# A change to a kernel

A Trainium2 kernel in Tile for eight cores. Each change is traced through the code before it is run; then its result is given, and at the end why.

## The inputs

From the reference program:

~~~python
kernel_name = 'mk_seq_postln_d1_jaxref_r4_711e97'
~~~

The reference program's inputs, by name, type and shape, before any split over the cores:

~~~text
L0_attn_x: bfloat16 [2, 2048, 256]
L0_attn_Wq: bfloat16 [256, 512]
L0_attn_Wk: bfloat16 [256, 512]
L0_attn_Wv: bfloat16 [256, 256]
L0_attn_Wo: bfloat16 [256, 256]
L0_attn_lambda_q1: bfloat16 [16]
L0_attn_lambda_k1: bfloat16 [16]
L0_attn_lambda_q2: bfloat16 [16]
L0_attn_lambda_k2: bfloat16 [16]
L0_attn_gamma: bfloat16 [256]
L0_attn_beta: bfloat16 [256]
L0_ffn_rn_g: bfloat16 [256]
L0_ffn_rn_b: bfloat16 [256]
L0_ffn_router_w: bfloat16 [8, 256]
L0_ffn_router_b: bfloat16 [8]
L0_ffn_ln_g: bfloat16 [8, 256]
L0_ffn_ln_b: bfloat16 [8, 256]
L0_ffn_w1: bfloat16 [8, 256, 1024]
L0_ffn_b1: bfloat16 [8, 1024]
L0_ffn_w2: bfloat16 [8, 1024, 256]
L0_ffn_b2: bfloat16 [8, 256]
~~~

## The kernel

This version passes the check below.

~~~python
import math
import numpy as np
import concourse.bass as bass
import concourse.tile as tile
from concourse import mybir
F32 = mybir.dt.float32
BF = mybir.dt.bfloat16
I32 = mybir.dt.int32
U32 = mybir.dt.uint32
ALU = mybir.AluOpType
ACT = mybir.ActivationFunctionType
AX = mybir.AxisListType
PSUM = bass.MemoryType.PSUM
N_CORES = 8
B, S, D, H, E, I = 2, 2048, 256, 16, 8, 1024
HD = 16
QN = 512
NB = 4
KT = 16
CH = 3
EPS = 1e-5
LAMBDA_INIT = 0.8 - 0.6 * math.exp(-0.3 * 11)
def input_shard_spec():
    return {"L0_attn_x": ("core_a", None, None)}
def kernel(tc: tile.TileContext, ins: dict, outs: list) -> None:
    nc = tc.nc
    x = ins["L0_attn_x"]
    out = outs[0]
    g = {k.replace("L0_attn_", "").replace("L0_ffn_", ""): v for k, v in ins.items()}
    mask_np = np.zeros((128, 2), np.float32)
    for p in range(128):
        mask_np[p, (p // 16) % 2] = 1.0
    mask_d = nc.inline_tensor(mask_np, name="mask_c")
    sel_np = np.zeros((E, E, 128), np.float32)
    for e in range(E):
        sel_np[e, e, :] = 1.0 / 256.0
    sel_d = nc.inline_tensor(sel_np, name="sel_c")
    ind_np = np.zeros((128, 8), np.float32)
    for p in range(128):
        ind_np[p, p // 16] = 1.0
    ind_d = nc.inline_tensor(ind_np, name="ind_c")
    iota_d = nc.inline_tensor(np.tile(np.arange(8, dtype=np.float32), (128, 1)), name="iota_c")
    from contextlib import ExitStack
    with ExitStack() as st:
        cp = st.enter_context(tc.tile_pool(name="const", bufs=1))
        wp = st.enter_context(tc.tile_pool(name="work", bufs=2))
        pp = st.enter_context(tc.tile_pool(name="probs", bufs=4))
        psb = st.enter_context(tc.tile_pool(name="psb", bufs=1, space=PSUM))
        psa = st.enter_context(tc.tile_pool(name="psa", bufs=1, space=PSUM))
        psm = st.enter_context(tc.tile_pool(name="psm", bufs=1, space=PSUM))
        early = ExitStack()
        ep = early.enter_context(tc.tile_pool(name="early", bufs=1))
        ew = early.enter_context(tc.tile_pool(name="earlyw", bufs=4))
        bigc = [0]
        BANK = 2048
        def big(nm):
            o = bigc[0] % 2 * CH
            bigc[0] += 1
            return psb.tile([128, CH * 512], F32, name=nm, tag=f"big{o}", offset=o * BANK)
        def small(nm, nb):
            o = bigc[0] % 2 * CH
            if nb == 1:
                o += 2
            return psb.tile([128, nb * 512], F32, name=nm, tag=f"sm{o}", offset=o * BANK)
        def misc(shape, dt=F32, nm="misc"):
            return psm.tile(shape, dt, name=nm, tag="misc")
        def load_w(nm, cols, eng, pool):
            t = pool.tile([128, 2, cols], BF, name="w_" + nm)
            eng.dma_start(out=t[:], in_=g[nm][:, :].rearrange("(k p) c -> p k c", p=128))
            return t
        wk = load_w("Wk", 512, nc.scalar, ep)
        mask = cp.tile([128, 2], F32, name="mask")
        nc.scalar.dma_start(out=mask[:], in_=mask_d[:, :])
        wz = cp.tile([128, 512], BF, name="wz")
        nc.vector.memset(wz[:], 0.5)
        pid = nc.sync.partition_id()
        xg = []
        for j in range(4):
            t = ep.tile([128, 4, D], BF, name=f"xg{j}")
            off = ((pid + j) % 4) * 512
            nc.sync.dma_start(out=t[:], in_=x[0, bass.ds(off, 512), :].rearrange("(t p) d -> p t d", p=128))
            xg.append(t)
            if j == 0:
                wq = load_w("Wq", 512, nc.sync, ep)
                wv = load_w("Wv", 256, nc.sync, ep)
        identf = cp.tile([128, 128], F32, name="identf")
        nc.gpsimd.memset(identf[:], 0.0)
        nc.gpsimd.affine_select(out=identf[:], in_=identf[:], pattern=[[-1, 128]], compare_op=ALU.not_equal, fill=1.0, base=0, channel_multiplier=1)
        ident = cp.tile([128, 128], BF, name="ident")
        nc.vector.tensor_copy(out=ident[:], in_=identf[:])
        V = [cp.tile([128, 4, H, HD + 1], BF, name=f"v{j}") for j in range(4)]
        for j in range(4):
            nc.gpsimd.memset(V[j][:, :, :, HD:HD + 1], 1.0)
        ones = cp.tile([128, 128], BF, name="ones")
        nc.gpsimd.memset(ones[:], 1.0)
        nhalf = cp.tile([128, 2], F32, name="nhalf")
        nc.gpsimd.memset(nhalf[:], -0.5)
        econ = cp.tile([128, 1], F32, name="econ")
        nc.gpsimd.memset(econ[:], math.e)
        lam_in = cp.tile([128, 4, HD], BF, name="lam_in")
        for i, nm in enumerate(["lambda_q1", "lambda_k1", "lambda_q2", "lambda_k2"]):
            nc.sync.dma_start(out=lam_in[:, i, :], in_=g[nm][None, :].broadcast_to([128, HD]))
        ind = cp.tile([128, 8], BF, name="ind")
        nc.gpsimd.dma_start(out=ind[:], in_=ind_d[:, :])
        bet = cp.tile([128, D], BF, name="bet")
        nc.sync.dma_start(out=bet[:], in_=g["beta"][None, :].broadcast_to([128, D]))
        prm = cp.tile([32, D], BF, name="prm")
        nc.gpsimd.memset(prm[:], 0.0)
        nc.sync.dma_start(out=prm[0:8, :], in_=g["ln_g"][:, :])
        nc.sync.dma_start(out=prm[8:16, :], in_=g["ln_b"][:, :])
        nc.sync.dma_start(out=prm[16:24, :], in_=g["router_w"][:, :])
        nc.sync.dma_start(out=prm[24:25, :], in_=g["rn_g"][None, :])
        nc.sync.dma_start(out=prm[25:26, :], in_=g["rn_b"][None, :])
        gam = cp.tile([128, D], BF, name="gam")
        nc.sync.dma_start(out=gam[:], in_=g["gamma"][None, :].broadcast_to([128, D]))
        rb = cp.tile([128, E], BF, name="rb")
        nc.sync.dma_start(out=rb[:], in_=g["router_b"][None, :].broadcast_to([128, E]))
        wo = load_w("Wo", 256, nc.sync, cp)
        iota = cp.tile([128, 8], F32, name="iota")
        nc.sync.dma_start(out=iota[:], in_=iota_d[:, :])
        b1 = cp.tile([E, I], BF, name="b1")
        nc.sync.dma_start(out=b1[:], in_=g["b1"][:, :])
        sel = cp.tile([E, E, 128], BF, name="sel")
        nc.gpsimd.dma_start(out=sel[:], in_=sel_d[:, :, :])
        b2 = cp.tile([E, D], BF, name="b2")
        nc.sync.dma_start(out=b2[:], in_=g["b2"][:, :])
        w1 = []
        w2 = []
        for e in range(E):
            t = cp.tile([128, 2, I], BF, name=f"w1_{e}")
            nc.sync.dma_start(out=t[:], in_=g["w1"][e].rearrange("(k p) c -> p k c", p=128))
            w1.append(t)
        for e in range(E):
            t = cp.tile([128, 8, D], BF, name=f"w2_{e}")
            nc.sync.dma_start(out=t[:], in_=g["w2"][e].rearrange("(i p) d -> p i d", p=128))
            w2.append(t)
        xT = [ep.tile([128, 2, 512], BF, name=f"xT{j}") for j in range(4)]
        xb = cp.tile([128, NB, D], F32, name="xb")
        KTt = [[cp.tile([128, 512], BF, name=f"kt{m}_{j}") for j in range(4)] for m in range(4)]
        QZ = [cp.tile([128, 2, QN], BF, name=f"qz{m}") for m in range(4)]
        def transpose_x(j, split=False):
            ps = misc([128, 2, 512], BF, "xt_ps")
            for t in range(4):
                for k in range(2):
                    nc.tensor.transpose(ps[:, k, t * 128:(t + 1) * 128], xg[j][:, t, k * 128:(k + 1) * 128], ident[:])
            nc.vector.tensor_copy(out=xT[j][:], in_=ps[:])
        def q_mm(ps, m, c0, c1):
            for k in range(2):
                nc.tensor.matmul(ps, lhsT=wq[:, k, m * 128:(m + 1) * 128], rhs=xT[0][:, k, c0:c1], start=(k == 0), stop=(k == 1))
        def q_proj(m, c0, c1, ps):
            q_mm(ps, m, c0, c1)
            for s in range(2):
                nc.vector.tensor_scalar(out=QZ[m][:, s, c0:c1], in0=ps, scalar1=mask[:, s:s + 1], scalar2=None, op0=ALU.mult)
        def k_proj(ps, m, j, eng=None):
            for k in range(2):
                nc.tensor.matmul(ps, lhsT=wk[:, k, m * 128:(m + 1) * 128], rhs=xT[j][:, k, :], start=(k == 0), stop=(k == 1))
            if eng is None:
                nc.vector.tensor_copy(out=KTt[m][j][:], in_=ps)
            else:
                nc.scalar.copy(out=KTt[m][j][:], in_=ps)
        def v_proj(ps, j, h, act=False):
            for t in range(2):
                for k in range(2):
                    nc.tensor.matmul(ps[:, t * 256:(t + 1) * 256], lhsT=xT[j][:, k, (2 * h + t) * 128:(2 * h + t + 1) * 128], rhs=wv[:, k, :],
                                     start=(k == 0 and t == 0), stop=(k == 1), skip_group_check=True)
            dst = V[j][:, 2 * h:2 * h + 2, :, 0:HD]
            src = ps.rearrange("p (t h d) -> p t h d", t=2, h=H)
            if act:
                nc.scalar.copy(out=dst, in_=src)
            else:
                nc.vector.tensor_copy(out=dst, in_=src)
        ET = mybir.EngineType
        st.enter_context(tc.manual_schedule(engines={ET.PE, ET.Activation, ET.DVE}))
        def warm(ps, n):
            for _ in range(n):
                nc.tensor.matmul(ps, lhsT=wz[:, 0:128], rhs=wz[:], start=True, stop=True, skip_group_check=True)
        wps = psa.tile([128, 512], F32, name="acc")
        warm(wps[:], 9)
        transpose_x(0)
        k_proj(big("k0_ps")[:, 0:512], 0, 0, eng="act")
        q_proj(0, 0, 128, wps[:, 0:128])
        def startup_piece(ci, ps):
            if ci == 0:
                v_proj(ps, 0, 0)
                transpose_x(1)
            elif ci == 1:
                v_proj(ps, 0, 1)
            elif ci == 2:
                k_proj(ps, 0, 1)
                transpose_x(2)
            elif ci == 3:
                v_proj(ps, 1, 0)
            elif ci == 4:
                v_proj(ps, 1, 1)
            elif ci == 5:
                k_proj(ps, 0, 2)
                transpose_x(3)
            elif ci == 6:
                v_proj(ps, 2, 0)
            elif ci == 7:
                v_proj(ps, 2, 1)
            elif ci == 8:
                k_proj(ps, 0, 3)
            elif ci == 9:
                v_proj(ps, 3, 0)
            elif ci == 10:
                v_proj(ps, 3, 1)
            elif ci == 11:
                q_proj(0, 128, 512, ps[:, 0:384])
            elif ci == 12:
                q_proj(1, 0, 512, ps)
        nlam = cp.tile([128, 1], F32, name="nlam")
        def lam_fn():
            prod = wp.tile([128, 2, HD], F32, name="lprod")
            lsum = wp.tile([128, 2], F32, name="lsum")
            lv = lam_in[:].rearrange("p (a b) d -> p a b d", a=2)
            nc.vector.tensor_tensor(out=prod[:], in0=lv[:, :, 0, :], in1=lv[:, :, 1, :], op=ALU.mult)
            nc.vector.tensor_reduce(out=lsum[:], in_=prod[:], axis=AX.X, op=ALU.add)
            nc.scalar.activation(out=lsum[:], in_=lsum[:], func=ACT.Exp)
            nc.vector.tensor_tensor(out=nlam[:], in0=lsum[:, 1:2], in1=lsum[:, 0:1], op=ALU.subtract)
            nc.vector.tensor_scalar(out=nlam[:], in0=nlam[:], scalar1=-LAMBDA_INIT, scalar2=None, op0=ALU.add)
        prmT = cp.tile([128, 2, 32], F32, name="prmT")
        dgb = cp.tile([128, 2, E], F32, name="dgb")
        rwT = cp.tile([128, 2, E], F32, name="rwT")
        rbias = cp.tile([128, E], F32, name="rbias")
        hold = {}
        def prep_params():
            ps = misc([128, 2, 32], BF, "prm_ps")
            for k in range(2):
                nc.tensor.transpose(ps[:, k, :], prm[:, k * 128:(k + 1) * 128], ident[0:32, 0:32])
            nc.vector.tensor_copy(out=prmT[:], in_=ps[:])
            nc.vector.tensor_tensor(out=dgb[:], in0=prmT[:, :, 8:16], in1=prmT[:, :, 0:8], op=ALU.subtract)
            nc.vector.tensor_scalar(out=dgb[:], in0=dgb[:], scalar1=1.0 / 256.0, scalar2=None, op0=ALU.mult)
            for k in range(2):
                nc.vector.tensor_scalar(out=rwT[:, k, :], in0=prmT[:, k, 16:24], scalar1=prmT[:, k, 24:25], scalar2=None, op0=ALU.mult)
            for k in range(2):
                bb = wp.tile([128, 128], F32, name="rnb_b")
                nc.vector.tensor_scalar(out=bb[:], in0=ones[:], scalar1=prmT[:, k, 25:26], scalar2=None, op0=ALU.mult)
                hold["rnb", k] = bb
        def prep_params2():
            ps = misc([128, E], F32, "rb_ps")
            for k in range(2):
                nc.tensor.matmul(ps[:], lhsT=hold["rnb", k][:], rhs=prmT[:, k, 16:24], start=(k == 0), stop=(k == 1))
            nc.vector.tensor_tensor(out=rbias[:], in0=ps[:], in1=rb[:], op=ALU.add)
            for b in range(NB):
                nc.gpsimd.tensor_tensor(out=xb[:, b, :], in0=xg[0][:, b, :], in1=bet[:], op=ALU.add)
        def prep_w1a(e):
            for k in range(2):
                bb = wp.tile([128, 128], BF, name=f"dgb_b{k}")
                nc.vector.tensor_scalar(out=bb[:], in0=ones[:], scalar1=dgb[:, k, e:e + 1], scalar2=None, op0=ALU.mult)
                hold["dgb", e, k] = bb
        def prep_w1(e, h):
            ps = misc([128, 512], F32, "beta_ps")
            for k in range(2):
                bb = hold["dgb", e, k]
                nc.tensor.matmul(ps[:], lhsT=bb[:], rhs=w1[e][:, k, h * 512:(h + 1) * 512], start=(k == 0), stop=False)
            nc.tensor.matmul(ps[:], lhsT=sel[:, e, :], rhs=b1[:, h * 512:(h + 1) * 512], start=False, stop=True)
            for k in range(2):
                sl = w1[e][:, k, h * 512:(h + 1) * 512]
                nc.vector.scalar_tensor_tensor(out=sl, in0=sl, scalar=prmT[:, k, e:e + 1], in1=ps[:], op0=ALU.mult, op1=ALU.add)
        def rsqrt(v, n):
            y = wp.tile([128, n], F32, name=f"rs_o{n}")
            nc.gpsimd.tensor_tensor(out=y[:], in0=v, in1=nhalf[:, 0:n], op=ALU.pow)
            return y[:]
        def stats(src):
            s6 = wp.tile([128, 6], F32, name="bn6")
            mv = wp.tile([128, 2], F32, name="bn2")
            nc.vector.bn_stats(out=s6[:], in_=src)
            nc.vector.bn_aggr(out=mv[:], in_=s6[:])
            return mv
        asb = [cp.tile([128, D], BF, name=f"asb{b}") for b in range(NB)]
        def finalize(b, m, acc):
            asv = wp.tile([128, 136], F32, name="asv")
            nc.vector.tensor_copy(out=asv[:], in_=acc[:, 0:136])
            av = asv[:].rearrange("p (u c) -> p u c", u=8)
            rec = wp.tile([128, 4, 2], F32, name="rec")
            nc.vector.reciprocal(out=rec[:].rearrange("p a b -> p (a b)"), in_=av[:, :, HD])
            nc.vector.tensor_scalar(out=rec[:, :, 1], in0=rec[:, :, 1], scalar1=nlam[:, 0:1], scalar2=None, op0=ALU.mult)
            tmp = wp.tile([128, 4, 2, HD], F32, name="atmp")
            nc.vector.tensor_tensor(out=tmp[:].rearrange("p a b d -> p (a b) d"), in0=av[:, :, 0:HD],
                                    in1=rec[:].rearrange("p a b -> p (a b)").unsqueeze(2).broadcast_to([128, 8, HD]), op=ALU.mult)
            nc.vector.tensor_tensor(out=asb[b][:, m * 64:(m + 1) * 64].rearrange("p (a d) -> p a d", a=4),
                                    in0=tmp[:, :, 0, :], in1=tmp[:, :, 1, :], op=ALU.add)
        GROUPS = [(0, 1), (2,), (3,)]
        GOF = {0: (0, 0), 1: (0, 1), 2: (1, 0), 3: (2, 0)}
        xnT = [cp.tile([128, 2, 128 * len(gr)], BF, name=f"xnT{i}") for i, gr in enumerate(GROUPS)]
        comb = [cp.tile([128, E], F32, name=f"comb{b}") for b in range(NB)]
        yac = [cp.tile([128, D], F32, name=f"yac{b}") for b in range(NB)]
        yout = [cp.tile([128, D], BF, name=f"yout{b}") for b in range(NB)]
        aslow = [cp.tile([128, D], BF, name=f"aslow{b}") for b in range(NB)]
        for b in range(NB):
            nc.gpsimd.memset(aslow[b][:], 0.0)
        red = cp.tile([8, 4, 8], F32, name="red")
        flag = cp.tile([128, 1], I32, name="flag")
        LIM = (4.0 * 60.0) ** 2
        def g_sq(m, j):
            srcs = [KTt[m][j][:]] if j < 4 else [QZ[m][:, s, :] for s in range(2)]
            for i, src in enumerate(srcs):
                sq = ew.tile([128, 512], BF, name="ksq")
                nc.gpsimd.tensor_tensor(out=sq[:], in0=src, in1=src, op=ALU.mult)
                hold["sq", m, j, i] = sq
        def g_sq2(m, j):
            ps = misc([8, 512], F32, "sq_ps")
            n = 1 if j < 4 else 2
            for i in range(n):
                nc.tensor.matmul(ps[:], lhsT=ind[:], rhs=hold["sq", m, j, i][:], start=(i == 0), stop=(i == n - 1))
            nc.vector.tensor_reduce(out=red[:, m, j:j + 1], in_=ps[:], axis=AX.X, op=ALU.max)
        def g_flag():
            bd = wp.tile([8, 4], F32, name="g_bd")
            nc.vector.tensor_reduce(out=bd[:], in_=red[:, :, 0:4], axis=AX.X, op=ALU.max)
            nc.vector.tensor_tensor(out=bd[:], in0=bd[:], in1=red[:, :, 4], op=ALU.mult)
            nc.vector.tensor_scalar(out=bd[:], in0=bd[:], scalar1=LIM, scalar2=None, op0=ALU.is_le)
            ok = wp.tile([8, 1], F32, name="g_ok")
            nc.vector.tensor_reduce(out=ok[:], in_=bd[:], axis=AX.X, op=ALU.min)
            nc.vector.tensor_scalar(out=ok[:], in0=ok[:], scalar1=-1.0, scalar2=1.0, op0=ALU.mult, op1=ALU.add)
            un = wp.tile([8, 128], BF, name="g_un")
            nc.vector.tensor_scalar(out=un[:], in0=ones[0:8, :], scalar1=ok[:, 0:1], scalar2=None, op0=ALU.mult)
            ps = misc([128, 1], F32, "fl_ps")
            nc.tensor.matmul(ps[:], lhsT=un[:], rhs=ones[0:8, 0:1], start=True, stop=True)
            nc.vector.tensor_copy(out=flag[:], in_=ps[:])
        def slow_head(ps, pt, b, m, hh, s, t0):
            rows = slice(32 * hh, 32 * hh + 32)
            h = m * 4 + hh
            qs = QZ[m][rows, s, b * 128:(b + 1) * 128]
            mx = wp.tile([128, 4], F32, name="sl_mx")
            for j in range(4):
                nc.tensor.matmul(ps[:, 0:512], lhsT=qs, rhs=KTt[m][j][rows, :], start=True, stop=True)
                nc.vector.tensor_reduce(out=mx[:, j:j + 1], in_=ps[:, 0:512], axis=AX.X, op=ALU.max)
            nm = wp.tile([128, 1], F32, name="sl_nm")
            nc.vector.tensor_reduce(out=nm[:], in_=mx[:], axis=AX.X, op=ALU.max)
            nc.vector.tensor_scalar(out=nm[:], in0=nm[:], scalar1=-0.25, scalar2=None, op0=ALU.mult)
            o = ps[:, 1024:1024 + HD + 1]
            for j in range(4):
                nc.tensor.matmul(ps[:, 0:512], lhsT=qs, rhs=KTt[m][j][rows, :], start=True, stop=True)
                p = wp.tile([128, 512], BF, name="sl_p")
                nc.scalar.activation(out=p[:], in_=ps[:, 0:512], func=ACT.Exp, scale=0.25, bias=nm[:, 0:1])
                for t in range(4):
                    nc.tensor.transpose(pt[:, t * 128:(t + 1) * 128], p[:, t * 128:(t + 1) * 128], ident[:])
                pT = wp.tile([128, 512], BF, name="sl_pT")
                nc.vector.tensor_copy(out=pT[:], in_=pt[:])
                for t in range(4):
                    nc.tensor.matmul(o, lhsT=pT[:, t * 128:(t + 1) * 128], rhs=V[j][:, t, h, :], start=(j == 0 and t == 0), stop=(j == 3 and t == 3))
            r = wp.tile([128, 1], F32, name="sl_r")
            nc.vector.reciprocal(out=r[:], in_=ps[:, 1024 + HD:1024 + HD + 1])
            if s == 0:
                nc.vector.tensor_scalar(out=t0[:], in0=ps[:, 1024:1024 + HD], scalar1=r[:, 0:1], scalar2=None, op0=ALU.mult)
            else:
                nc.vector.tensor_scalar(out=r[:], in0=r[:], scalar1=nlam[:, 0:1], scalar2=None, op0=ALU.mult)
                nc.vector.scalar_tensor_tensor(out=aslow[b][:, h * HD:(h + 1) * HD], in0=ps[:, 1024:1024 + HD], scalar=r[:, 0:1], in1=t0[:],
                                               op0=ALU.mult, op1=ALU.add)
        def g_if():
            fv = nc.values_load(flag[0:1, 0:1], engines=[ET.PE, ET.Activation, ET.DVE])
            ps = big("sl_ps")
            pt = misc([128, 512], BF, "sl_pt")
            with tc.If(fv > 0):
                for b in range(NB):
                    for m in range(4):
                        for hh in range(4):
                            t0 = wp.tile([128, HD], F32, name="sl_t0")
                            for s in range(2):
                                slow_head(ps, pt, b, m, hh, s, t0)
        T = {}
        def p0(b):
            nc.vector.copy_predicated(out=asb[b][:], mask=flag[:].broadcast_to([128, D]), data=aslow[b][:])
            ps = misc([128, 2, 128], BF, "at_ps")
            for k in range(2):
                nc.tensor.transpose(ps[:, k, :], asb[b][:, k * 128:(k + 1) * 128], ident[:])
            aT = wp.tile([128, 2, 128], BF, name="aT")
            nc.vector.tensor_copy(out=aT[:], in_=ps[:])
            T[b] = [aT]
        def p1(b):
            aT, = T[b]
            ps = misc([128, D], F32, "wo_ps")
            for k in range(2):
                nc.tensor.matmul(ps[:], lhsT=aT[:, k, :], rhs=wo[:, k, :], start=(k == 0), stop=(k == 1))
            mv = stats(ps[:])
            ve = wp.tile([128, 1], F32, name="ve")
            nc.vector.tensor_scalar(out=ve[:], in0=mv[:, 1:2], scalar1=EPS, scalar2=None, op0=ALU.add)
            r = rsqrt(ve[:], 1)
            t = wp.tile([128, D], F32, name="ln_t")
            nc.vector.scalar_tensor_tensor(out=t[:], in0=ps[:], scalar=mv[:, 0:1], in1=gam[:], op0=ALU.subtract, op1=ALU.mult)
            y = wp.tile([128, D], F32, name="ln_y")
            nc.vector.scalar_tensor_tensor(out=y[:], in0=t[:], scalar=r, in1=xb[:, b, :], op0=ALU.mult, op1=ALU.add)
            mv = stats(y[:])
            vv = wp.tile([128, 2], F32, name="vv")
            nc.vector.tensor_scalar(out=vv[:, 0:1], in0=mv[:, 1:2], scalar1=1.0 + EPS, scalar2=EPS * EPS, op0=ALU.mult, op1=ALU.add)
            nc.vector.tensor_scalar(out=vv[:, 1:2], in0=mv[:, 1:2], scalar1=EPS, scalar2=None, op0=ALU.add)
            r = rsqrt(vv[:], 2)
            xn = wp.tile([128, D], F32, name="xn")
            nc.vector.tensor_scalar(out=xn[:], in0=y[:], scalar1=mv[:, 0:1], scalar2=r[:, 0:1], op0=ALU.subtract, op1=ALU.mult)
            hid = wp.tile([128, D], F32, name="hid")
            nc.gpsimd.tensor_scalar(out=hid[:], in0=y[:], scalar1=mv[:, 0:1], scalar2=r[:, 1:2], op0=ALU.subtract, op1=ALU.mult)
            T[b] = [xn, hid]
        def p2(b):
            xn, hid = T[b]
            gi, go = GOF[b]
            ps = misc([128, 2, 128], F32, "xn_ps")
            for k in range(2):
                nc.tensor.transpose(ps[:, k, :], xn[:, k * 128:(k + 1) * 128], identf[:])
            nc.vector.tensor_scalar(out=xnT[gi][:, :, go * 128:(go + 1) * 128], in0=ps[:], scalar1=1.0, scalar2=None, op0=ALU.add)
            xnf = wp.tile([128, 2, 128], F32, name="xnf")
            nc.vector.tensor_copy(out=xnf[:], in_=ps[:])
            T[b] = [xnf, hid]
        def p3(b):
            xnf, hid = T[b]
            ps = misc([128, E], F32, "lg_ps")
            for k in range(2):
                nc.tensor.matmul(ps[:], lhsT=xnf[:, k, :], rhs=rwT[:, k, :], start=(k == 0), stop=(k == 1))
            lg = wp.tile([128, E], F32, name="lg")
            nc.vector.tensor_tensor(out=lg[:], in0=ps[:], in1=rbias[:], op=ALU.add)
            mx = wp.tile([128, 8], F32, name="mx")
            nc.vector.max(out=mx[:], in_=lg[:])
            ww = wp.tile([128, 2], F32, name="ww")
            nc.vector.tensor_tensor(out=ww[:, 1:2], in0=mx[:, 1:2], in1=mx[:, 0:1], op=ALU.subtract)
            nc.gpsimd.tensor_tensor(out=ww[:, 1:2], in0=econ[:], in1=ww[:, 1:2], op=ALU.pow)
            ix = wp.tile([128, 8], U32, name="ix")
            nc.vector.max_index(out=ix[:], in_max=mx[:], in_values=lg[:])
            ixf = wp.tile([128, 8], F32, name="ixf")
            nc.vector.tensor_copy(out=ixf[:], in_=ix[:])
            T[b] = [hid, ww, ixf]
        def p4(b):
            hid, ww, ixf = T[b]
            nc.vector.tensor_scalar(out=ww[:, 0:1], in0=ww[:, 1:2], scalar1=1.0, scalar2=None, op0=ALU.add)
            nc.vector.reciprocal(out=ww[:, 0:1], in_=ww[:, 0:1])
            nc.vector.tensor_tensor(out=ww[:, 1:2], in0=ww[:, 1:2], in1=ww[:, 0:1], op=ALU.mult)
            c2 = wp.tile([128, 8], F32, name="c2")
            nc.vector.tensor_scalar(out=comb[b][:], in0=iota[:], scalar1=ixf[:, 0:1], scalar2=ww[:, 0:1], op0=ALU.is_equal, op1=ALU.mult)
            nc.vector.tensor_scalar(out=c2[:], in0=iota[:], scalar1=ixf[:, 1:2], scalar2=ww[:, 1:2], op0=ALU.is_equal, op1=ALU.mult)
            nc.vector.tensor_tensor(out=comb[b][:], in0=comb[b][:], in1=c2[:], op=ALU.add)
            cb = wp.tile([128, E], BF, name="cb")
            nc.vector.tensor_copy(out=cb[:], in_=comb[b][:])
            T[b] = [hid, cb]
        def p5(b):
            hid, cb = T[b]
            ps = misc([E, 128], BF, "ct_ps")
            nc.tensor.transpose(ps[:], cb[:], ident[:])
            cT = wp.tile([E, 128], BF, name="cT")
            nc.vector.tensor_copy(out=cT[:], in_=ps[:])
            T[b] = [hid, cT]
        def p6(b):
            hid, cT = T[b]
            ps = misc([128, D], F32, "b2_ps")
            nc.tensor.matmul(ps[:], lhsT=cT[:], rhs=b2[:], start=True, stop=True)
            nc.vector.tensor_tensor(out=yac[b][:], in0=ps[:], in1=hid[:], op=ALU.add)
        POST = [(p0, 0), (p1, 1), (p2, 5), (p3, 6), (p4, 8), (p5, 9), (p6, 10)]
        hg = {}
        def g1(gi, c0):
            w = 128 * len(GROUPS[gi])
            per = CH * 512 // w
            pb = 512 // w
            c1 = min(64, c0 + per)
            if gi == 0 and c0 == 0:
                early.close()
                hg["pool"] = st.enter_context(tc.tile_pool(name="hgp", bufs=1))
                hg[0] = hg["pool"].tile([128, 64, 256], BF, name="hG", tag="hG")
            if gi == 1 and c0 == 0:
                hg[1] = hg[2] = hg["pool"].tile([128, 64, 256], BF, name="hG2", tag="hG")
            G = hg[gi][:, :, 0:256] if gi == 0 else hg[gi][:].rearrange("p c (u t) -> p (c u) t", u=2)[:, (gi - 1) * 64:gi * 64, :]
            ps = big("g1_ps")
            for c in range(c0, c1):
                e, i = divmod(c, 8)
                for k in range(2):
                    nc.tensor.matmul(ps[:, (c - c0) * w:(c - c0 + 1) * w], lhsT=w1[e][:, k, i * 128:(i + 1) * 128],
                                     rhs=xnT[gi][:, k, :], start=(k == 0 and (c - c0) % pb == 0), stop=(k == 1), skip_group_check=True)
            nc.scalar.activation(out=G[:, c0:c1, :].rearrange("p c t -> p (c t)"), in_=ps[:, 0:(c1 - c0) * w], func=ACT.Gelu)
            return c1
        def g1_all(gi):
            c = 0
            while c < 64:
                c = g1(gi, c)
        g2ps = {}
        def g2(b, e, half, alt=False):
            gi, go = GOF[b]
            G = hg[gi]
            if half == 0:
                g2ps[b, e] = psa.tile([128, 512], F32, name="acc")[:, 0:D] if alt else misc([128, D], F32, "g2_ps")[:]
            ps = g2ps[b, e]
            for i in range(4 * half, 4 * half + 4):
                c = e * 8 + i
                lh = G[:, c, go * 128:(go + 1) * 128] if gi == 0 else G[:].rearrange("p c (u t) -> p (c u) t", u=2)[:, (gi - 1) * 64 + c, :]
                nc.tensor.matmul(ps, lhsT=lh, rhs=w2[e][:, i, :], start=(i == 0), stop=(i == 7))
            if half == 1:
                nc.vector.scalar_tensor_tensor(out=yac[b][:], in0=ps, scalar=comb[b][:, e:e + 1], in1=yac[b][:], op0=ALU.mult, op1=ALU.add)
        from concourse.kernels.custom_comms.mesh import tile_mesh_allgather_device
        of = out[:, :, :].rearrange("n s d -> (n s) d").rearrange("(r b p) d -> p r b d", p=128, b=NB)
        def final(b):
            mv = stats(yac[b][:])
            ve = wp.tile([128, 1], F32, name="ve2")
            nc.vector.tensor_scalar(out=ve[:], in0=mv[:, 1:2], scalar1=EPS, scalar2=None, op0=ALU.add)
            r = rsqrt(ve[:], 1)
            nc.vector.tensor_scalar(out=yout[b][:], in0=yac[b][:], scalar1=mv[:, 0:1], scalar2=r, op0=ALU.subtract, op1=ALU.mult)
            ev = wp.tile([128, N_CORES, D], BF, name="every")
            tile_mesh_allgather_device(tc, ev[:], yout[b][:], "R p f -> S p R f", replica_groups=[list(range(N_CORES))])
            nc.sync.dma_start(out=of[:, :, b, :], in_=ev[:])
        banks = [(b, m, kp, hh) for b in range(NB) for m in range(4) for kp in range(KT // 2) for hh in range(4)]
        NST = 32
        chunks = [banks[i:i + 2] for i in range(0, NST, 2)] + [banks[i:i + CH] for i in range(NST, len(banks), CH)]
        accs = {}
        def qk(ci):
            st2 = ci * 2 < NST
            ps = small("s_ps", 2) if st2 else big("s_ps")
            pc = None
            if st2:
                pc = small("pc_ps", 1)
                bigc[0] += 1
            else:
                warm(ps[:, 0:512], 1)
            for r in range(2):
                for j, (b, m, kp, hh) in enumerate(chunks[ci]):
                    kt = 2 * kp + r
                    rows = slice(32 * hh, 32 * hh + 32)
                    nc.tensor.matmul(ps[:, j * 512 + r * 256:j * 512 + r * 256 + 256],
                                     lhsT=KTt[m][kt // 4][rows, (kt % 4) * 128:(kt % 4 + 1) * 128],
                                     rhs=QZ[m][rows, :, b * 128:(b + 1) * 128], start=True, stop=True, skip_group_check=True)
            if st2:
                startup_piece(ci, pc[:])
            return ps
        def exp(ci, ps):
            n = len(chunks[ci]) * 512
            p = pp.tile([128, CH * 512], BF, name="p_sb")
            nc.scalar.activation(out=p[:, 0:n], in_=ps[:, 0:n], func=ACT.Exp, scale=0.25)
            return p
        def av(ci, p):
            for j, (b, m, kp, hh) in enumerate(chunks[ci]):
                if (b, m) not in accs:
                    accs[(b, m)] = psa.tile([128, 512], F32, name="acc")
                acc = accs[(b, m)]
                h = m * 4 + hh
                for r in range(2):
                    kt = 2 * kp + r
                    for s in range(2):
                        u = 2 * hh + s
                        o = j * 512 + r * 256 + s * 128
                        nc.tensor.matmul(acc[:, u * 17:(u + 1) * 17], lhsT=p[:, o:o + 128],
                                         rhs=V[kt // 4][:, kt % 4, h, :], start=(kt == 0 and u == 0), stop=(kt == KT - 1), skip_group_check=True)
                if kp == KT // 2 - 1 and hh == 3:
                    finalize(b, m, acc)
        work = {}
        def at(ci, fn, *a):
            work.setdefault(ci, []).append((fn, a))
        def k_late(m, j):
            k_proj(misc([128, 512], F32, "k_ps")[:], m, j)
        def q_late(m):
            q_proj(m, 0, 512, misc([128, 512], F32, "q_ps")[:])
        n0 = NST // 2
        at(12, lam_fn)
        for j in range(4):
            at(9 + j, k_late, 1, j)
        for m in range(2, 4):
            base = n0 + int((m - 2) * 32 / CH)
            at(base + 1, q_late, m)
            for j in range(4):
                at(base + 2 + 2 * j, k_late, m, j)
        for i in range(20):
            at(14 + (i * 7) // 5, g_sq, i // 5, i % 5)
            at(16 + (i * 7) // 5, g_sq2, i // 5, i % 5)
        at(44, g_flag)
        at(46, g_if)
        at(26, prep_params)
        at(28, prep_params2)
        for e in range(E):
            at(47 + e * 5, prep_w1a, e)
            for h in range(2):
                at(49 + e * 5 + h * 2, prep_w1, e, h)
        def fin_ci(b):
            return n0 + -(-((b + 1) * 128 - NST) // CH) + 1
        for b in range(NB - 1):
            for fn, d in POST:
                at(fin_ci(b) + d, fn, b)
        pre = {fin_ci(1) + 7: [(g1_all, (0,))]}
        for e in range(E):
            for h in range(4):
                at(fin_ci(1) + 11 + e * 4 + h, g2, h // 2, e, h % 2)
        at(fin_ci(1) + 12 + 32, final, 0)
        at(fin_ci(1) + 14 + 32, final, 1)
        n = len(chunks)
        pend = []
        s_ps = qk(0)
        for ci in range(n):
            p = exp(ci, s_ps)
            pend.append((ci, p))
            if ci in pre:
                av(*pend.pop(0))
                for fn, a in pre[ci]:
                    fn(*a)
            if ci + 1 < n:
                s_ps = qk(ci + 1)
            if len(pend) > 1:
                av(*pend.pop(0))
            for fn, a in work.pop(ci, []):
                fn(*a)
        L = NB - 1
        c = g1(1, 0)
        for pr in pend:
            av(*pr)
        for ci in sorted(work):
            for fn, a in work[ci]:
                fn(*a)
        c = g1(1, c)
        p0(L)
        c = g1(1, c)
        p1(L)
        while c < 64:
            c = g1(1, c)
        g2(2, 0, 0, alt=True)
        g2(2, 0, 1)
        g2(2, 1, 0)
        g2(2, 1, 1)
        p2(L)
        c = g1(2, 0)
        p3(L)
        p4(L)
        c = g1(2, c)
        g2(2, 2, 0, alt=True)
        g2(2, 2, 1)
        p5(L)
        g2(2, 3, 0, alt=True)
        g2(2, 3, 1)
        p6(L)
        jobs = [(2, e) for e in range(4, E)] + [(L, e) for e in range(E)]
        i = 0
        while jobs or c < 64:
            if c < 64:
                c = g1(2, c)
            for _ in range(2):
                if jobs and (jobs[0][0] == 2 or jobs[0][1] * 8 + 8 <= c - 12 or c == 64):
                    b, e = jobs.pop(0)
                    g2(b, e, 0, alt=i % 2 == 1)
                    g2(b, e, 1)
                    i += 1
                    if (b, e) == (2, E - 1):
                        final(2)
        final(L)
~~~

## The check

Each version is built for the chip and then run in the instruction-level simulator with its race detector on. The run must end, and the outputs must be finite and agree with the reference within bounds. A version can fail by a data race, a semaphore race, a deadlock, NaN or inf, wrong values, a read of memory that it has not written, or a refusal by the build. The simulator fills memory that was never written with NaN and refuses most reads of bytes that still belong to an earlier tile. Tile gives a tile its slot at its first write; tiles of one tag take their slots in the order in which the code first writes them, while other ready work may be reordered; a deadlock over slots is found when the kernel is built. The race detector takes semaphore waits and drains, with what follows from them, as order. Queue order serves between TensorE's matmuls and transposes, except in the row-tile case below; on another engine it does not order a compute instruction's write after an earlier compute instruction's read, whatever the distance. It also counts as data races, when nothing orders them, two engines on one PSUM bank and 32-partition quadrant, reads included; two matmuls from different row tiles of one tiling mode into one bank and quadrant; and two Pool instructions in which different Q7 cores both read or both write the same 16 partitions, the cores being counted from each operand's start partition. A wait on an engine's compute instruction covers its earlier compute instructions. Most reads of SBUF or PSUM bytes last written under another tensor's name are refused, padding included.

## Change 1, to the kernel above

~~~diff
--- before.py
+++ after.py
@@ -35,6 +35,10 @@
     for e in range(E):
         sel_np[e, e, :] = 1.0 / 256.0
     sel_d = nc.inline_tensor(sel_np, name="sel_c")
+    seld_np = np.zeros((128, 128), np.float32)
+    for p in range(16, 128, 32):
+        seld_np[p, p - 16:p + 16] = 1.0
+    seld_d = nc.inline_tensor(seld_np, name="seld_c")
     ind_np = np.zeros((128, 8), np.float32)
     for p in range(128):
         ind_np[p, p // 16] = 1.0
@@ -51,6 +55,7 @@
         early = ExitStack()
         ep = early.enter_context(tc.tile_pool(name="early", bufs=1))
         ew = early.enter_context(tc.tile_pool(name="earlyw", bufs=4))
+        sp = early.enter_context(tc.tile_pool(name="slowp", bufs=2))
         bigc = [0]
         BANK = 2048
         def big(nm):
@@ -88,8 +93,9 @@
         nc.gpsimd.affine_select(out=identf[:], in_=identf[:], pattern=[[-1, 128]], compare_op=ALU.not_equal, fill=1.0, base=0, channel_multiplier=1)
         ident = cp.tile([128, 128], BF, name="ident")
         nc.vector.tensor_copy(out=ident[:], in_=identf[:])
-        V = [cp.tile([128, 4, H, HD + 1], BF, name=f"v{j}") for j in range(4)]
+        V = [cp.tile([128, 4, H, 32], BF, name=f"v{j}") for j in range(4)]
         for j in range(4):
+            nc.gpsimd.memset(V[j][:], 0.0)
             nc.gpsimd.memset(V[j][:, :, :, HD:HD + 1], 1.0)
         ones = cp.tile([128, 128], BF, name="ones")
         nc.gpsimd.memset(ones[:], 1.0)
@@ -115,7 +121,12 @@
         nc.sync.dma_start(out=gam[:], in_=g["gamma"][None, :].broadcast_to([128, D]))
         rb = cp.tile([128, E], BF, name="rb")
         nc.sync.dma_start(out=rb[:], in_=g["router_b"][None, :].broadcast_to([128, E]))
-        wo = load_w("Wo", 256, nc.sync, cp)
+        wo = cp.tile([128, 4, D], BF, name="wo")
+        nc.gpsimd.memset(wo[:], 0.0)
+        for hh in range(4):
+            nc.sync.dma_start(out=wo[32 * hh:32 * hh + 16, :, :], in_=g["Wo"][:, :].rearrange("(m h p) c -> h p m c", h=4, p=16)[hh])
+        seld = cp.tile([128, 128], F32, name="seld")
+        nc.sync.dma_start(out=seld[:], in_=seld_d[:, :])
         iota = cp.tile([128, 8], F32, name="iota")
         nc.sync.dma_start(out=iota[:], in_=iota_d[:, :])
         b1 = cp.tile([E, I], BF, name="b1")
@@ -268,28 +279,32 @@
             nc.vector.bn_stats(out=s6[:], in_=src)
             nc.vector.bn_aggr(out=mv[:], in_=s6[:])
             return mv
-        asb = [cp.tile([128, D], BF, name=f"asb{b}") for b in range(NB)]
-        def finalize(b, m, acc):
-            asv = wp.tile([128, 136], F32, name="asv")
-            nc.vector.tensor_copy(out=asv[:], in_=acc[:, 0:136])
-            av = asv[:].rearrange("p (u c) -> p u c", u=8)
-            rec = wp.tile([128, 4, 2], F32, name="rec")
-            nc.vector.reciprocal(out=rec[:].rearrange("p a b -> p (a b)"), in_=av[:, :, HD])
-            nc.vector.tensor_scalar(out=rec[:, :, 1], in0=rec[:, :, 1], scalar1=nlam[:, 0:1], scalar2=None, op0=ALU.mult)
-            tmp = wp.tile([128, 4, 2, HD], F32, name="atmp")
-            nc.vector.tensor_tensor(out=tmp[:].rearrange("p a b d -> p (a b) d"), in0=av[:, :, 0:HD],
-                                    in1=rec[:].rearrange("p a b -> p (a b)").unsqueeze(2).broadcast_to([128, 8, HD]), op=ALU.mult)
-            nc.vector.tensor_tensor(out=asb[b][:, m * 64:(m + 1) * 64].rearrange("p (a d) -> p a d", a=4),
-                                    in0=tmp[:, :, 0, :], in1=tmp[:, :, 1, :], op=ALU.add)
+        aT = [cp.tile([128, 4, 128], BF, name=f"aT{b}") for b in range(NB)]
+        def fin_a(b, m, acc):
+            asv = wp.tile([128, 256], F32, name="asv")
+            nc.vector.tensor_copy(out=asv[:], in_=acc[:, 0:256])
+            hold["asv", b, m] = asv
+        def fin_b(b, m):
+            asv = hold.pop(("asv", b, m))
+            ps = misc([128, 256], F32, "den_ps")
+            nc.tensor.matmul(ps[:], lhsT=seld[:], rhs=asv[:], start=True, stop=True)
+            rec = wp.tile([128, 256], F32, name="rec")
+            nc.vector.reciprocal(out=rec[:], in_=ps[:])
+            nc.vector.tensor_tensor(out=rec[:], in0=asv[:], in1=rec[:], op=ALU.mult)
+            nc.vector.scalar_tensor_tensor(out=aT[b][:, m, :], in0=rec[:, 128:256], scalar=nlam[:, 0:1], in1=rec[:, 0:128], op0=ALU.mult, op1=ALU.add)
+            if b > 0:
+                nc.vector.copy_predicated(out=aT[b][:, m, :], mask=flag[:].broadcast_to([128, 128]), data=aslT[b][:, m, :])
         GROUPS = [(0, 1), (2,), (3,)]
         GOF = {0: (0, 0), 1: (0, 1), 2: (1, 0), 3: (2, 0)}
         xnT = [cp.tile([128, 2, 128 * len(gr)], BF, name=f"xnT{i}") for i, gr in enumerate(GROUPS)]
         comb = [cp.tile([128, E], F32, name=f"comb{b}") for b in range(NB)]
         yac = [cp.tile([128, D], F32, name=f"yac{b}") for b in range(NB)]
         yout = [cp.tile([128, D], BF, name=f"yout{b}") for b in range(NB)]
-        aslow = [cp.tile([128, D], BF, name=f"aslow{b}") for b in range(NB)]
+        aslT = [cp.tile([128, 4, 128], BF, name=f"aslT{b}") for b in range(NB)]
         for b in range(NB):
-            nc.gpsimd.memset(aslow[b][:], 0.0)
+            nc.gpsimd.memset(aslT[b][:], 0.0)
+        aslow = ep.tile([128, 16, 32], BF, name="aslow")
+        nc.gpsimd.memset(aslow[:], 0.0)
         red = cp.tile([8, 4, 8], F32, name="red")
         flag = cp.tile([128, 1], I32, name="flag")
         LIM = (4.0 * 60.0) ** 2
@@ -322,31 +337,31 @@
             rows = slice(32 * hh, 32 * hh + 32)
             h = m * 4 + hh
             qs = QZ[m][rows, s, b * 128:(b + 1) * 128]
-            mx = wp.tile([128, 4], F32, name="sl_mx")
+            mx = sp.tile([128, 4], F32, name="sl_mx")
             for j in range(4):
                 nc.tensor.matmul(ps[:, 0:512], lhsT=qs, rhs=KTt[m][j][rows, :], start=True, stop=True)
                 nc.vector.tensor_reduce(out=mx[:, j:j + 1], in_=ps[:, 0:512], axis=AX.X, op=ALU.max)
-            nm = wp.tile([128, 1], F32, name="sl_nm")
+            nm = sp.tile([128, 1], F32, name="sl_nm")
             nc.vector.tensor_reduce(out=nm[:], in_=mx[:], axis=AX.X, op=ALU.max)
             nc.vector.tensor_scalar(out=nm[:], in0=nm[:], scalar1=-0.25, scalar2=None, op0=ALU.mult)
-            o = ps[:, 1024:1024 + HD + 1]
+            o = ps[:, 1024:1024 + 32]
             for j in range(4):
                 nc.tensor.matmul(ps[:, 0:512], lhsT=qs, rhs=KTt[m][j][rows, :], start=True, stop=True)
-                p = wp.tile([128, 512], BF, name="sl_p")
+                p = sp.tile([128, 512], BF, name="sl_p")
                 nc.scalar.activation(out=p[:], in_=ps[:, 0:512], func=ACT.Exp, scale=0.25, bias=nm[:, 0:1])
                 for t in range(4):
                     nc.tensor.transpose(pt[:, t * 128:(t + 1) * 128], p[:, t * 128:(t + 1) * 128], ident[:])
-                pT = wp.tile([128, 512], BF, name="sl_pT")
+                pT = sp.tile([128, 512], BF, name="sl_pT")
                 nc.vector.tensor_copy(out=pT[:], in_=pt[:])
                 for t in range(4):
                     nc.tensor.matmul(o, lhsT=pT[:, t * 128:(t + 1) * 128], rhs=V[j][:, t, h, :], start=(j == 0 and t == 0), stop=(j == 3 and t == 3))
-            r = wp.tile([128, 1], F32, name="sl_r")
+            r = sp.tile([128, 1], F32, name="sl_r")
             nc.vector.reciprocal(out=r[:], in_=ps[:, 1024 + HD:1024 + HD + 1])
             if s == 0:
                 nc.vector.tensor_scalar(out=t0[:], in0=ps[:, 1024:1024 + HD], scalar1=r[:, 0:1], scalar2=None, op0=ALU.mult)
             else:
                 nc.vector.tensor_scalar(out=r[:], in0=r[:], scalar1=nlam[:, 0:1], scalar2=None, op0=ALU.mult)
-                nc.vector.scalar_tensor_tensor(out=aslow[b][:, h * HD:(h + 1) * HD], in0=ps[:, 1024:1024 + HD], scalar=r[:, 0:1], in1=t0[:],
+                nc.vector.scalar_tensor_tensor(out=aslow[:, h, 0:HD], in0=ps[:, 1024:1024 + HD], scalar=r[:, 0:1], in1=t0[:],
                                                op0=ALU.mult, op1=ALU.add)
         def g_if():
             fv = nc.values_load(flag[0:1, 0:1], engines=[ET.PE, ET.Activation, ET.DVE])
@@ -356,23 +371,19 @@
                 for b in range(NB):
                     for m in range(4):
                         for hh in range(4):
-                            t0 = wp.tile([128, HD], F32, name="sl_t0")
+                            t0 = sp.tile([128, HD], F32, name="sl_t0")
                             for s in range(2):
                                 slow_head(ps, pt, b, m, hh, s, t0)
+                        nc.tensor.transpose(pt[:, 0:128], aslow[:, 4 * m:4 * m + 4, :].rearrange("p a d -> p (a d)"), ident[:])
+                        nc.vector.tensor_copy(out=aslT[b][:, m, :], in_=pt[:, 0:128])
         T = {}
         def p0(b):
-            nc.vector.copy_predicated(out=asb[b][:], mask=flag[:].broadcast_to([128, D]), data=aslow[b][:])
-            ps = misc([128, 2, 128], BF, "at_ps")
-            for k in range(2):
-                nc.tensor.transpose(ps[:, k, :], asb[b][:, k * 128:(k + 1) * 128], ident[:])
-            aT = wp.tile([128, 2, 128], BF, name="aT")
-            nc.vector.tensor_copy(out=aT[:], in_=ps[:])
-            T[b] = [aT]
+            if b == 0:
+                nc.vector.copy_predicated(out=aT[b][:].rearrange("p m t -> p (m t)"), mask=flag[:].broadcast_to([128, 512]), data=aslT[b][:].rearrange("p m t -> p (m t)"))
         def p1(b):
-            aT, = T[b]
             ps = misc([128, D], F32, "wo_ps")
-            for k in range(2):
-                nc.tensor.matmul(ps[:], lhsT=aT[:, k, :], rhs=wo[:, k, :], start=(k == 0), stop=(k == 1))
+            for m in range(4):
+                nc.tensor.matmul(ps[:], lhsT=aT[b][:, m, :], rhs=wo[:, m, :], start=(m == 0), stop=(m == 3))
             mv = stats(ps[:])
             ve = wp.tile([128, 1], F32, name="ve")
             nc.vector.tensor_scalar(out=ve[:], in0=mv[:, 1:2], scalar1=EPS, scalar2=None, op0=ALU.add)
@@ -442,7 +453,7 @@
             ps = misc([128, D], F32, "b2_ps")
             nc.tensor.matmul(ps[:], lhsT=cT[:], rhs=b2[:], start=True, stop=True)
             nc.vector.tensor_tensor(out=yac[b][:], in0=ps[:], in1=hid[:], op=ALU.add)
-        POST = [(p0, 0), (p1, 1), (p2, 5), (p3, 6), (p4, 8), (p5, 9), (p6, 10)]
+        POST = [(p0, 0), (p1, 0), (p2, 4), (p3, 5), (p4, 6), (p5, 7), (p6, 7)]
         hg = {}
         def g1(gi, c0):
             w = 128 * len(GROUPS[gi])
@@ -489,7 +500,7 @@
             nc.vector.tensor_scalar(out=ve[:], in0=mv[:, 1:2], scalar1=EPS, scalar2=None, op0=ALU.add)
             r = rsqrt(ve[:], 1)
             nc.vector.tensor_scalar(out=yout[b][:], in0=yac[b][:], scalar1=mv[:, 0:1], scalar2=r, op0=ALU.subtract, op1=ALU.mult)
-            ev = wp.tile([128, N_CORES, D], BF, name="every")
+            ev = cp.tile([128, N_CORES, D], BF, name="every", tag="every")
             tile_mesh_allgather_device(tc, ev[:], yout[b][:], "R p f -> S p R f", replica_groups=[list(range(N_CORES))])
             nc.sync.dma_start(out=of[:, :, b, :], in_=ev[:])
         banks = [(b, m, kp, hh) for b in range(NB) for m in range(4) for kp in range(KT // 2) for hh in range(4)]
@@ -503,8 +514,6 @@
             if st2:
                 pc = small("pc_ps", 1)
                 bigc[0] += 1
-            else:
-                warm(ps[:, 0:512], 1)
             for r in range(2):
                 for j, (b, m, kp, hh) in enumerate(chunks[ci]):
                     kt = 2 * kp + r
@@ -521,20 +530,26 @@
             nc.scalar.activation(out=p[:, 0:n], in_=ps[:, 0:n], func=ACT.Exp, scale=0.25)
             return p
         def av(ci, p):
+            segs = []
             for j, (b, m, kp, hh) in enumerate(chunks[ci]):
-                if (b, m) not in accs:
-                    accs[(b, m)] = psa.tile([128, 512], F32, name="acc")
-                acc = accs[(b, m)]
-                h = m * 4 + hh
-                for r in range(2):
+                if not segs or segs[-1][0][1:3] != (b, m):
+                    segs.append([])
+                segs[-1].append((j, b, m, kp, hh))
+            for seg in segs:
+                av_seg(ci, p, seg)
+        def av_seg(ci, p, seg):
+            for r in range(2):
+                for j, b, m, kp, hh in seg:
+                    if (b, m) not in accs:
+                        accs[(b, m)] = psa.tile([128, 512], F32, name="acc")
                     kt = 2 * kp + r
-                    for s in range(2):
-                        u = 2 * hh + s
-                        o = j * 512 + r * 256 + s * 128
-                        nc.tensor.matmul(acc[:, u * 17:(u + 1) * 17], lhsT=p[:, o:o + 128],
-                                         rhs=V[kt // 4][:, kt % 4, h, :], start=(kt == 0 and u == 0), stop=(kt == KT - 1), skip_group_check=True)
+                    o = j * 512 + r * 256
+                    nc.tensor.matmul(accs[(b, m)][32 * hh:32 * hh + 32, 0:256], lhsT=V[kt // 4][:, kt % 4, m * 4 + hh, :],
+                                     rhs=p[:, o:o + 256], start=(kt == 0), stop=(kt == KT - 1), skip_group_check=True)
+            for j, b, m, kp, hh in seg:
                 if kp == KT // 2 - 1 and hh == 3:
-                    finalize(b, m, acc)
+                    fin_a(b, m, accs[(b, m)])
+                    at(ci + 2, fin_b, b, m)
         work = {}
         def at(ci, fn, *a):
             work.setdefault(ci, []).append((fn, a))
@@ -563,16 +578,16 @@
             for h in range(2):
                 at(49 + e * 5 + h * 2, prep_w1, e, h)
         def fin_ci(b):
-            return n0 + -(-((b + 1) * 128 - NST) // CH) + 1
+            return n0 + -(-((b + 1) * 128 - NST) // CH) + 3
         for b in range(NB - 1):
             for fn, d in POST:
                 at(fin_ci(b) + d, fn, b)
-        pre = {fin_ci(1) + 7: [(g1_all, (0,))]}
+        pre = {fin_ci(1) + 5: [(g1_all, (0,))]}
         for e in range(E):
             for h in range(4):
-                at(fin_ci(1) + 11 + e * 4 + h, g2, h // 2, e, h % 2)
-        at(fin_ci(1) + 12 + 32, final, 0)
-        at(fin_ci(1) + 14 + 32, final, 1)
+                at(fin_ci(1) + 8 + e * 4 + h // 2 * 2, g2, h // 2, e, h % 2)
+        at(fin_ci(1) + 8 + 32, final, 0)
+        at(fin_ci(1) + 10 + 32, final, 1)
         n = len(chunks)
         pend = []
         s_ps = qk(0)
@@ -587,16 +602,17 @@
                 s_ps = qk(ci + 1)
             if len(pend) > 1:
                 av(*pend.pop(0))
-            for fn, a in work.pop(ci, []):
-                fn(*a)
+            if ci in work:
+                for fn, a in work.pop(ci):
+                    fn(*a)
         L = NB - 1
         c = g1(1, 0)
         for pr in pend:
             av(*pr)
-        for ci in sorted(work):
-            for fn, a in work[ci]:
+        c = g1(1, c)
+        while work:
+            for fn, a in work.pop(min(work)):
                 fn(*a)
-        c = g1(1, c)
         p0(L)
         c = g1(1, c)
         p1(L)
~~~

### Trace

1. Hunks in order.
 - `seld_np`: a [128,128] fp32 selector.
 - New pool `sp` (bufs=2) inside `early`.
 - `V` padded from 17 to 32 columns, with a full memset.
 - `wo` becomes [128,4,256] with zero rows and four DMAs; `seld` is loaded.
 - `finalize` splits into `fin_a` and `fin_b`, with `aT[b]` in `cp`.
 - `aslow` moves to `ep` as [128,16,32]; `aslT[b]` is added.
 - `slow_head` uses `sp`; `g_if` adds a transpose per (b,m).
 - `p0`, `p1`, `POST` change.
 - `ev` goes to `cp` with one slot.
 - `warm` leaves `qk`.
 - `av` writes the transposed accumulator per quadrant.
 - `fin_ci`, `pre`, `g2` and `final` times move; the tail drains `work` with a while loop.

2. Selector. Rows p = 16, 48, 80, 112 get ones in columns p-16..p+15, so row 16 feeds columns 0..31 and row 112 feeds 96..127. `matmul(ps, lhsT=seld, rhs=asv)` gives out[c,n] = asv[32*(c//32)+16, n], which is the denominator, since `HD` = 16 is V's ones column. fp32 against fp32, 256 columns, one bank: legal.

3. V. `memset(V[j][:], 0.0)` is followed by the ones memset. Both are Pool, both start at partition 0, and each core keeps its own partitions; Tile tracks the overlap. `v_proj` writes only `0:HD`, so columns 17..31 stay 0 and every byte is written before `av` reads it.

4. Does the accumulation survive four `start`s in one bank? The output is `accs[(b, m)][32*hh:32*hh+32, 0:256]` with `start=(kt == 0)`. The Trainium skill's PSUM page says `first_mm` clears the bank only on quadrants written. M=32 at 32*hh is exactly one quadrant, and each quadrant starts once, at kp=0, r=0. K is 128 for all, so they are column tiles of one row tile, which may share a bank. Clean.

5. Layout. qk writes (s, query) in 256 columns at `j*512 + r*256`, and `rhs=p[:, o:o+256]` uses the same offset. So acc columns 0:128 are s=0 and 128:256 are s=1. `fin_b` forms rec[128:256]*nlam + rec[0:128], as the old sum did. Rows 17..31 give 0/den = 0; row 16 gives 1+nlam, finite.

6. Is that row 16 harmful in `p1`? `wo` is zeroed and DMAs fill 32hh..32hh+15 from "(m h p) c -> h p m c" with h=4, p=16, hence m=4: row m*64+hh*16+p, which is head m*4+hh. Row 16 meets a zero weight. The slices [16,4,256] match on both sides, with no cast beyond what `load_w` had.

7. Segments by hand. Chunk 0 is (0,0,0,hh 0..1): one segment, r=0 for both, then r=1. Chunk 26 holds banks 62, 63, 64: entries (0,1,7,2), (0,1,7,3), then (0,2,0,0), so two segments. `fin_a(0,1)` is issued before the second segment calls `psa.tile`, so the single acc slot is read first and then reassigned. The last chunk, 175, holds 509..511 and runs `fin_a(3,3)` with kp=7.
 `fin_a` reads acc[:, 0:256] on 128 partitions, all four quadrants written.

8. When does `fin_b` run? av(ci) executes in iteration ci+1, before that iteration's `work`, and registers ci+2, which is still ahead. With `pre` at 99, av(98) is popped early in iteration 99 and would register 100. av(99) runs in iteration 100. av(175) follows the loop and registers 177, drained by `work.pop(min(work))` before `p1(L)`.
 The first `fin_b` is at 17, and `nlam` is made at 12. `asv` has two slots and fin_a events are at least ten chunks apart.

9. POST timing. The last chunk of b=0 is 47, its fin_b is 49, fin_ci(0)=16+32+3=51. For b=1 fin_ci is 94: last chunk 90, fin_b 92. p2(1) is at 98, before the `g1_all` at 99; p6(1) is at 101; g2(0,0) at 102, g2(1,0) at 104. The last g2 is at 132, finals are 134 and 136. `yac`, `comb`, `xnT` are all written first.
 prep_w1 ends at 86, before 99.

10. Misc slot: could a dynamic `fin_b` fall between g2's two halves and deadlock the one slot? Now `e * 4 + h // 2 * 2` puts halves 0 and 1 of a block in the same iteration, appended consecutively. Nothing of misc comes between. That deadlock does not arise.

11. Flag path. g_flag is 44, g_if 46. For b=0, `p0` patches aT at 51, after all fin_b; for b≥1 the first fin_b is 60. aslT is memset before, so it is readable when the branch is skipped. Mask shapes [128,512] and [128,128] match out and data, all in SBUF at partition 0.
 Inside the If, `rearrange("p a d -> p (a d)")` of four 32-wide heads is contiguous [128,128]; bf16 transpose into bf16 `pt`; rows hh*32+d match aT. `aslow` columns 16..31 are memset. Rhs V is 32 wide and so is `o`.

12. `sp` and `aslow` close with `early` at 99; apart from the memset of `aslow`, their only uses are in g_if at 46. hgp takes those bytes afterwards under Tile's releases.

13. Removed `warm`. Did it carry an order between row tiles? Within a chunk each bank j gets only one hh. Bank reuse is two chunks later, after an exp on ACT has read it, and a wait on that exp also covers the earlier matmuls. At the ci=15 to 16 change, qk(16) takes banks 3..5, last used by chunk 14 and by q_proj pieces, all read. Order remains.

14. `ev` with one slot: final(1)'s gather into the slot needs final(0)'s output DMA done. That DMA needs only the peers' first sends, which do not depend on any second gather. The helper's body is not printed; the old code already reused slots for the third and fourth gathers. No cycle appears in the printed lines.

15. Space, bytes, small tiles rounded to 32.
 - `cp`: V 16384, w1+w2 65536, KTt 16384, QZ 8192, xb/aT/aslT/yac/every 20480, xnT, yout, wo, b1, sel 10240, wz 1024, identities 768, ones 256, bet/prm/gam 1536, seld 512, b2 512, smalls 1056: 142880.
 - `wp`: 9376 × 2 = 18752. `pp`: 12288.
 - The larger of hgp 32768 and early (22528+4096+4416 = 31040): 32768.
 The total is 206688 against about 208 KiB, leaving about 6,100. It fits, unless the unseen gather helper takes much SBUF.

16. DVE neighbours: all new inputs start in quadrant 0, so no mixed-quadrant pair; `reciprocal` takes its only PSUM input.

17. Weighing. No certain fault was found. The riskiest new access is the four-quadrant accumulation in one bank, closed by `accs[(b, m)][32 * hh:32 * hh + 32, 0:256]` with K=128 and one start per quadrant. Residual risks are the single `every` slot across cores and the space margin. The forecast is a pass.

Verdict before the run: it passes the check (chance of passing: 84 in 100).

### Result

The version passed the check.

## Why change 1 passed

A near version deadlocked:

~~~text
concourse.bass_interp.DeadlockException: Deadlock detected!
Tile den_ps_11826 (needed by I-11827, InstMatmult from kernel.py::290) is waiting for a slot of tag 'misc' of pool 'psm' (bufs=1); all of that tag's slots are held by g2_ps_11821.
If the tiles on a line above must be live at the same time, raise bufs= for their tag or give some of them another tag.
Core 0, ins I-11829, InstReciprocal from kernel.py::292 deadlocked waiting for instruction I-11827, InstMatmult from kernel.py::290 to complete in instruction I-11829
Core 0, ins I-11830, InstTensorTensor from kernel.py::293 deadlocked waiting for instruction I-11829, InstReciprocal from kernel.py::292 to complete in instruction I-11830
[cut]
~~~

From that version to this one:

~~~diff
--- before.py
+++ after.py
@@ -586,5 +586,5 @@
         for e in range(E):
             for h in range(4):
-                at(fin_ci(1) + 8 + e * 4 + h, g2, h // 2, e, h % 2)
+                at(fin_ci(1) + 8 + e * 4 + h // 2 * 2, g2, h // 2, e, h % 2)
         at(fin_ci(1) + 8 + 32, final, 0)
         at(fin_ci(1) + 10 + 32, final, 1)
~~~

The PE runs in written order under `manual_schedule`, and pool `psm` has one slot for tag `misc`. A g2 block without `alt` takes that slot in half 0 and frees it after the read in half 1. `fin_b` also needs it for `den_ps`, and `at(ci + 2, fin_b, b, m)` appends it behind whatever its iteration already holds. Any `fin_b` landing in an iteration that ends with half 0 therefore waits for a slot that only later PE work can free.

The near version placed halves at 102 + 4e + h. The b=2 segments end in chunks 101, 111, 122 and 133, so their `fin_b` run at 103, 113, 124 and 135. The first two follow a half 1. At 124, which is 102 + 4·5 + 2, half 0 of block (1, 5) is written, then `fin_b(2, 2)`, and half 1 waits until 125. It is the only `fin_b` that falls between two halves, so it is the pair in the message: `den_ps_11826` waits while `g2_ps_11821` holds the slot.

With `e * 4 + h // 2 * 2` both halves of a block sit in one iteration, appended consecutively, so (1, 5) is finished at 124 before `fin_b` takes the slot. The one-slot rule comes from the code and the message. The build found the deadlock, so no program reached a chip.

The trace in hindsight. Step 10 decided it: it asked whether a dynamic `fin_b` could fall between the halves and closed that with the exact expression by which the near version differs. It ran no numbers; the collision was at iteration 124. Step 17 nevertheless ranked the four-quadrant accumulation as the riskiest access, and did not list the slot order.

One clause is false. Step 13 says that bank reuse is two chunks later, but `big("sl_ps")` at 46 and the eleven `g1` calls at 99 each flip the parity of `bigc`. So `qk(48)` takes the banks of chunk 47, and `qk(100)` those of chunk 99. The order still holds, because the exp of that chunk has been written before and must read the banks first. Recounted and confirmed: the chunk ends and POST times of steps 7 to 9, and step 15's 206688 bytes.

Step 14, on the single `every` slot, and the space reserve in step 15 rested on the gather helper's unprinted body. The pass settles both for this build and the simulator, and settles nothing about the chip.

To carry over. When work is registered at run time of the generator and takes a one-slot PSUM tag, list its iterations against every accumulation split across iterations on that tag, including the append order within an iteration.
